# Block of gated memory attention and a feed-forward with product-key experts

A Trainium2 kernel in raw Bass, and a series of changes to it. Each change is traced through the code, then its result is given.

The kernel first turns and folds the weights: the tensor engine fills eight PSUM banks in rotation and the scalar engine copies them to SBUF. It then streams tiles of 128 rows through `pipeline`, where one trip of `body(a, f, g)` handles the attention of tile `a`, the expert scoring and selection of tile `f = a - 1`, and the output sum of tile `g = a - 2`. Sync loads and stores rows, gpsimd computes inverse deviations and key sums, the tensor engine runs matmuls and transposes, the scalar engine evaluates `Exp` and `Silu` and evicts PSUM, and the vector engine does the rest. Several PSUM banks hold two operands side by side, for example `t_ps` with `sk_ps`, `v_ps` with `y_ps`, and `mem_ps` with `at_ps`. Counting semaphores that are never reset order the engines, each wait naming the count that its producers must have reached.

## The inputs

The reference program's inputs, by name, type and shape:

~~~text
L0_attn_hidden_states: float32 [8, 2048, 256]
L0_attn_w_q: float32 [256, 256]
L0_attn_w_k: float32 [256, 256]
L0_attn_w_v: float32 [256, 256]
L0_attn_w_o: float32 [256, 256]
L0_attn_gate: float32 [1]
L0_attn_memory: float32 [256, 256]
L0_attn_memory_norm: float32 [256]
L0_ffn_W_up: float32 [1024, 256]
L0_ffn_W_down: float32 [256, 1024]
L0_ffn_W_q: float32 [512, 256]
L0_ffn_keys: float32 [4, 64, 2, 64]
L0_ffn_down_embed: float32 [1024, 256]
L0_ffn_up_embed: float32 [1024, 256]
~~~

## The kernel

This version passes the check below.

~~~python
import concourse.bass as bass
from concourse import mybir
from contextlib import ExitStack
def sandwich_kernel(nc, hidden, w_q, w_k, w_v, w_o, gate, memory, memory_norm,
                    W_up, W_down, W_rq, keys, down_embed, up_embed, out):
    fp32 = mybir.dt.float32
    ALU = mybir.AluOpType
    ACT = mybir.ActivationFunctionType
    AX = mybir.AxisListType
    BATCH, SEQ, D = hidden.shape
    P = 128
    DC = D // P
    TILES = BATCH * SEQ // P
    CHUNKS = SEQ // P
    INNER = W_up.shape[0]
    IC = INNER // P
    HEADS, NKEYS, SIDES, KDIM = keys.shape
    GROUPS = SIDES * HEADS
    EXPERTS = down_embed.shape[0]
    EC = EXPERTS // P
    XIN = EXPERTS // NKEYS
    TOP = 8
    HALF = 512
    LAST_IN = EXPERTS - 1
    LN_EPS = 1e-5
    EPS = 1e-6
    SLOTS = 4
    x_tiles = hidden.rearrange("b (c p) d -> p c b d", p=P)
    out_tiles = out.rearrange("b (c p) d -> p c b d", p=P)
    ctx = ExitStack()
    with ctx:
        def sb(name, shape, dt=fp32):
            return ctx.enter_context(nc.sbuf_tensor(name, shape, dt))
        def sem(name):
            return ctx.enter_context(nc.semaphore(name))
        keys_in = sb("keys_in", [NKEYS, HEADS, SIDES, KDIM])
        row_in = sb("row_in", [1, 1 + D])
        wqT, wkT, woT, memT = (sb(n, [P, DC, D]) for n in ("wqT", "wkT", "woT", "memT"))
        wvo = sb("wvo", [P, DC, D])
        mem_x = sb("mem_x", [P, DC, D + 1])
        wupT = sb("wupT", [P, DC, INNER])
        deT = sb("deT", [P, DC, EXPERTS])
        wdownT = sb("wdownT", [P, IC, D])
        ue = sb("ue", [P, EC, D])
        keysT = sb("keysT", [KDIM, GROUPS, NKEYS])
        route = sb("route", [P, DC, GROUPS * NKEYS])
        ident = sb("ident", [P, P])
        causal = sb("causal", [P, P])
        ones_row = sb("ones_row", [1, P])
        minus_half = sb("minus_half", [P, 1])
        ln_eps = sb("ln_eps", [P, 1])
        gates = sb("gates", [P, 2])
        gtmp = sb("gtmp", [P, 4])
        x_in = sb("x_in", [P, SLOTS, D])
        x_mid = sb("x_mid", [P, SLOTS, D])
        x_out = sb("x_out", [P, D])
        stats = sb("stats", [P, 4, 6])
        mv = sb("mv", [P, 4, 2])
        var_eps = sb("var_eps", [P, 4])
        rstd = sb("rstd", [P, 4])
        xn1, xn2, ln_o, ln_y, mix = (sb(n, [P, D]) for n in ("xn1", "xn2", "ln_o", "ln_y", "mix"))
        xn1T, xn2T = (sb(n, [P, DC, P]) for n in ("xn1T", "xn2T"))
        eqk = sb("eqk", [P, 2 * DC, P])
        sig = sb("sig", [P, 2 * DC, P])
        z_add = sb("z_add", [P, DC])
        v_one = sb("v_one", [P, D + 1])
        sk_nat = sb("sk_nat", [P, D])
        at = sb("at", [P, P])
        dens = sb("dens", [P, 2])
        rden = sb("rden", [P, 2])
        coef = sb("coef", [P, 2])
        state = sb("state", [P, BATCH, DC, D + 1])
        scores = sb("scores", [P, GROUPS, NKEYS])
        top = sb("top", [P, GROUPS, TOP])
        x_key = sb("x_key", [P, HEADS, TOP], mybir.dt.uint32)
        clamped = sb("clamped", [P, HEADS, TOP])
        cand = sb("cand", [P, HEADS, TOP, TOP])
        best = sb("best", [P, HEADS, TOP])
        neg_max = sb("neg_max", [P, HEADS])
        NC = HEADS * TOP * TOP
        cdif = sb("cdif", [P, NC + HEADS * TOP])
        cmask = sb("cmask", [P, HEADS, TOP, TOP])
        zsum = sb("zsum", [P, HEADS])
        rz = sb("rz", [P, HEADS])
        z_last = sb("z_last", [P, NC])
        w_last = sb("w_last", [P, 1])
        down = sb("down", [P, EXPERTS])
        sums = sb("sums", [P, HEADS, XIN, NKEYS])
        prob = sb("prob", [P, HEADS, EXPERTS])
        wexp = sb("wexp", [P, HEADS, EXPERTS])
        wsum = sb("wsum", [P, EXPERTS])
        hT = sb("hT", [P, IC, P])
        gT = sb("gT", [P, EC, P])
        wq_in, wk_in, wv_in, wo_in, mem_in = (
            sums[:, :, :, :].rearrange("p h x y -> p (h x y)")[:, n * DC * D:(n + 1) * DC * D].rearrange("p (c n) -> p c n", n=D)
            for n in range(5))
        wup_in = wexp[:, 0:2, :].rearrange("p h n -> p (h n)").rearrange("p (c n) -> p c n", n=D)
        wdown_in = wexp[:, 2:4, :].rearrange("p h n -> p (h n)").rearrange("p (c n) -> p c n", n=INNER)
        de_in = prob[:, 0:2, :].rearrange("p h n -> p (h n)").rearrange("p (c n) -> p c n", n=D)
        wrq_in = prob[0:KDIM, 2:4, :].rearrange("p h n -> p (h n)").rearrange("p (c n) -> p c n", n=D)
        bank = [ctx.enter_context(nc.psum_tensor(f"bank{n}", [P, HALF], fp32)) for n in range(8)]
        t_ps = bank[0][:, 0:D]
        sk_ps = bank[0][:, D:2 * D]
        qk_ps = bank[1]
        v_ps = bank[2][:, 0:D]
        y_ps = bank[2][:, D:2 * D]
        mem_ps = bank[3][:, 0:D + 1]
        at_ps = bank[3][:, HALF - P:HALF]
        num_ps = bank[4][:, 0:D + 1]
        ds_ps = bank[5]
        even_ps, odd_ps = bank[6], bank[7]
        s_w = sem("weights_in")
        s_const = sem("constants_ready")
        s_set_ps = sem("setup_in_psum")
        s_set_sb = sem("setup_evicted")
        s_gate = sem("gate_steps")
        s_mem_x = sem("memory_norm_in")
        s_x = sem("x_loaded")
        s_stored = sem("x_stored")
        (s_xn1, s_xn1T_ps, s_xn1T, s_qk_ps, s_eqk, s_emin, s_sig, s_v_ps, s_v, s_sk_ps, s_sk, s_at_ps, s_at,
         s_mem_ps, s_num_ps, s_ds_ps, s_state, s_dens, s_rden, s_coef, s_mix_mem, s_mix, s_ln_o, s_xmid) = (
            sem(n) for n in (
                "xn1_ready", "xn1T_in_psum", "xn1T_ready", "qk_in_psum", "exp_qk_ready", "exp_capped", "sigma_ready",
                "v_in_psum", "v_ready", "sk_in_psum", "sk_ready", "scores_in_psum", "scores_masked", "mem_in_psum",
                "num_in_psum", "state_add_in_psum", "state_ready", "denominators", "denominators_inverted",
                "coefficients", "mix_memory_part", "mix_ready", "mix_normed", "x_mid_ready"))
        (s_xn2, s_xn2T_ps, s_xn2T, s_sc_ps, s_sc, s_top, s_xkey, s_clamped, s_cand, s_best, s_negm, s_cdif, s_cexp,
         s_cm1, s_cm2, s_zsum, s_rz, s_pe, s_zlast, s_d_ps, s_d, s_sum, s_prob, s_sel, s_zexp, s_u_ps) = (
            sem(n) for n in (
                "xn2_ready", "xn2T_in_psum", "xn2T_ready", "route_scores_in_psum", "route_scores_ready", "top_keys",
                "x_key_ready", "clamped_ready", "candidates_ready", "best_ready", "neg_max_ready", "differences_ready",
                "cand_exp_ready", "cand_mask_best", "cand_mask_clamped", "softmax_sums", "softmax_inverses",
                "cand_prob_ready", "last_expert_in_ready", "down_halves_in_psum", "down_halves_ready",
                "head_sums_ready", "head_probs_ready", "head_selected", "head_inputs_ready", "up_halves_in_psum"))
        (s_hT, s_wexp, s_wlast, s_w2, s_w1, s_wsum, s_g_ps, s_gT, s_y_ps, s_ln_y, s_out) = (
            sem(n) for n in (
                "hidden_halves_ready", "head_weights_ready", "last_expert_weight", "head_pairs_added", "heads_added",
                "expert_weights_ready", "expert_weights_T_in_psum", "expert_weights_T_ready", "y_in_psum",
                "y_normed", "x_out_ready"))
        LN_X, LN_O, LN_M, LN_Y = range(4)
        s_stats = [sem(f"ln_stats_{n}") for n in ("x", "o", "mid", "y")]
        s_mv = [sem(f"ln_moments_{n}") for n in ("x", "o", "mid", "y")]
        s_veps = [sem(f"ln_var_eps_{n}") for n in ("x", "o", "mid", "y")]
        s_rstd = [sem(f"ln_rstd_{n}") for n in ("x", "o", "mid", "y")]
        def wait(eng, s, value):
            if not isinstance(value, int) or value > 0:
                eng.wait_ge(s, value)
        def alone(eng):
            eng.wait_ge(s_const, 1)
        def pipeline(eng, body):
            body(0, None, None)
            body(1, 0, None)
            body(2, 1, 0)
            with eng.Fori(3, TILES) as i:
                body(i, i - 1, i - 2)
            body(None, TILES - 1, TILES - 2)
            body(None, None, TILES - 1)
        def slot(t):
            return t % SLOTS if isinstance(t, int) else t & (SLOTS - 1)
        def seq_of(t):
            return t % BATCH if isinstance(t, int) else t & (BATCH - 1)
        def chunk_of(t):
            return t // BATCH if isinstance(t, int) else (t >> (BATCH.bit_length() - 1)) & (CHUNKS - 1)
        def square_blocks(w):
            return [w[:, rc, dc * P:(dc + 1) * P] for dc in range(DC) for rc in range(DC)]
        def tall_blocks(w, dc, half):
            return [w[:, rc, dc * P:(dc + 1) * P] for rc in range(4 * half, 4 * half + 4)]
        turned = [(square_blocks(w_in), wT[:, :, :].rearrange("p c n -> p (c n)"))
                  for w_in, wT in ((wo_in, woT), (mem_in, memT), (wq_in, wqT), (wk_in, wkT))]
        for w_in, wT in ((wup_in, wupT), (de_in, deT)):
            turned += [(tall_blocks(w_in, dc, half), wT[:, dc, half * HALF:(half + 1) * HALF])
                       for dc in range(DC) for half in range(2)]
        for pair in range(IC // 2):
            turned.append(([wdown_in[:, dc, ic * P:(ic + 1) * P] for ic in (2 * pair, 2 * pair + 1) for dc in range(DC)],
                           wdownT[:, 2 * pair:2 * pair + 2, :].rearrange("p c n -> p (c n)")))
        TURNED = len(turned)
        SET_KEYS, SET_WVO, SET_MEM, SET_ROUTE, SET_GATE = TURNED, TURNED + 1, TURNED + 2, TURNED + 3, TURNED + 3 + DC
        SET_ALL = SET_GATE + 1
        LOADS = 12
        block = ctx.enter_context(nc.Block())
        @block.sync
        def _(sp):
            for dst, src in ((wo_in, w_o), (mem_in, memory), (wq_in, w_q), (wk_in, w_k), (wv_in, w_v),
                             (wup_in, W_up), (de_in, down_embed), (wdown_in, W_down), (ue, up_embed)):
                sp.dma_start(dst[:, :, :], src.rearrange("(c p) n -> p c n", p=P)).then_inc(s_w, 16)
            sp.dma_start(wrq_in[:, :, :], W_rq.rearrange("(g n) d -> n g d", n=KDIM)).then_inc(s_w, 16)
            sp.dma_start(keys_in[:, :, :, :], keys.rearrange("h k s n -> k h s n")).then_inc(s_w, 16)
            sp.dma_start(row_in[:, 0:1], gate.rearrange("(a n) -> a n", a=1)).then_inc(s_w, 16)
            sp.dma_start(row_in[:, 1:1 + D], memory_norm.rearrange("(a n) -> a n", a=1)).then_inc(s_mem_x, 16)
            for dc in range(DC):
                sp.dma_start(mem_x[:, dc, D:D + 1],
                             memory_norm[dc * P:(dc + 1) * P].rearrange("(p a) -> p a", a=1)).then_inc(s_mem_x, 16)
            def load(t):
                wait(sp, s_xmid, t - SLOTS + 1)
                wait(sp, s_x, 16 * t)
                alone(sp)
                sp.dma_start(x_in[:, slot(t), :], x_tiles[:, chunk_of(t), seq_of(t), :]).then_inc(s_x, 16)
            def store(t):
                sp.wait_ge(s_out, t + 1)
                alone(sp)
                sp.dma_start(out_tiles[:, chunk_of(t), seq_of(t), :], x_out[:, :]).then_inc(s_stored, 16)
            AHEAD = 2
            for t in range(2 + AHEAD):
                load(t)
            with sp.Fori(2, TILES - AHEAD) as i:
                load(i + AHEAD)
                store(i - 2)
            for t in range(TILES - AHEAD - 2, TILES):
                store(t)
            sp.wait_ge(s_stored, 16 * TILES)
        @block.gpsimd
        def _(pool):
            nc.gpsimd.memset(ident[:, :], 0.0).then_inc(s_const, 1)
            nc.gpsimd.memset(causal[:, :], 1.0).then_inc(s_const, 1)
            nc.gpsimd.memset(minus_half[:, :], -0.5).then_inc(s_const, 1)
            nc.gpsimd.memset(ln_eps[:, :], LN_EPS).then_inc(s_const, 1)
            nc.gpsimd.memset(ones_row[:, :], 1.0).then_inc(s_const, 1)
            nc.gpsimd.memset(v_one[:, D:D + 1], 1.0).then_inc(s_const, 1)
            for b in range(BATCH):
                nc.gpsimd.memset(state[:, b, :, :], 0.0).then_inc(s_state, 1)
            pool.wait_ge(s_const, 6)
            nc.gpsimd.affine_select(out=ident[:, :], in_=ident[:, :], compare_op=ALU.not_equal, fill=1.0, base=0,
                                    pattern=[[-1, P]], channel_multiplier=1).then_inc(s_const, 1)
            nc.gpsimd.affine_select(out=causal[:, :], in_=causal[:, :], compare_op=ALU.is_ge, fill=0.0, base=0,
                                    pattern=[[1, P]], channel_multiplier=-1).then_inc(s_const, 1)
            pool.wait_ge(s_const, 8)
            def inverse_std(n, t):
                pool.wait_ge(s_mv[n], t + 1)
                nc.gpsimd.tensor_tensor(var_eps[:, n:n + 1], mv[:, n, 1:2], ln_eps[:, :], ALU.add).then_inc(s_veps[n], 1)
                pool.wait_ge(s_veps[n], t + 1)
                nc.gpsimd.tensor_tensor(rstd[:, n:n + 1], var_eps[:, n:n + 1], minus_half[:, :], ALU.pow).then_inc(s_rstd[n], 1)
            def body(a, f, g):
                if a is not None:
                    inverse_std(LN_X, a)
                if f is not None:
                    pool.wait_ge(s_sc, f + 1)
                    for h in range(HEADS):
                        wait(pool, s_sel, HEADS * f - HEADS + h + 1)
                        wait(pool, s_prob, HEADS * f - HEADS + h + 1)
                        nc.gpsimd.tensor_tensor(
                            sums[:, h, :, :],
                            scores[:, h, 0:XIN].unsqueeze(2).broadcast_to([P, XIN, NKEYS]),
                            scores[:, HEADS + h, :].unsqueeze(1).broadcast_to([P, XIN, NKEYS]),
                            ALU.add).then_inc(s_sum, 1)
                if a is not None:
                    inverse_std(LN_O, a)
                if g is not None:
                    inverse_std(LN_Y, g)
                if a is not None:
                    inverse_std(LN_M, a)
            pipeline(pool, body)
        @block.tensor
        def _(pe):
            pe.wait_ge(s_const, 8)
            pe.wait_ge(s_w, 16 * LOADS)
            pe.wait_ge(s_mem_x, 16 * (1 + DC))
            def setup_bank(n):
                wait(pe, s_set_sb, n - 7)
                return bank[n % 8]
            for n, (blocks, _) in enumerate(turned):
                b = setup_bank(n)
                for k, w in enumerate(blocks):
                    last = nc.tensor.transpose(b[:, k * P:(k + 1) * P], w, ident[:, :])
                last.then_inc(s_set_ps, 1)
            b = setup_bank(SET_KEYS)
            for side in range(SIDES):
                for h in range(HEADS):
                    g = side * HEADS + h
                    last = nc.tensor.transpose(b[0:KDIM, g * NKEYS:(g + 1) * NKEYS], keys_in[:, h, side, :],
                                               ident[0:NKEYS, 0:NKEYS])
            last.then_inc(s_set_ps, 1)
            pe.wait_ge(s_set_sb, 2)
            for n, lhs in ((SET_WVO, wv_in), (SET_MEM, memT)):
                b = setup_bank(n)
                for dc in range(DC):
                    for mc in range(DC):
                        last = nc.tensor.matmul(b[:, dc * D:(dc + 1) * D], lhs[:, mc, dc * P:(dc + 1) * P], woT[:, mc, :],
                                                start=(mc == 0), stop=(mc == DC - 1))
                last.then_inc(s_set_ps, 1)
            pe.wait_ge(s_set_sb, SET_KEYS + 1)
            for dc in range(DC):
                b = setup_bank(SET_ROUTE + dc)
                for g in range(GROUPS):
                    last = nc.tensor.matmul(b[:, g * NKEYS:(g + 1) * NKEYS], wrq_in[:, g, dc * P:(dc + 1) * P],
                                            keysT[:, g, :], start=True, stop=True)
                last.then_inc(s_set_ps, 1)
            nc.tensor.matmul(setup_bank(SET_GATE)[:, 0:1 + D], ones_row[:, :], row_in[:, :],
                             start=True, stop=True).then_inc(s_set_ps, 1)
            pe.wait_ge(s_set_sb, SET_ALL)
            pe.wait_ge(s_gate, 6)
            def body(a, f, g):
                if f is not None:
                    pe.wait_ge(s_xn2, f + 1)
                    wait(pe, s_xn1T, f + 1)
                    wait(pe, s_sk, f + 1)
                    for c in range(DC):
                        last = nc.tensor.transpose(t_ps[:, c * P:(c + 1) * P], xn2[:, c * P:(c + 1) * P], ident[:, :])
                    last.then_inc(s_xn2T_ps, 1)
                if a is not None:
                    pe.wait_ge(s_xn1, a + 1)
                    wait(pe, s_xn2T, a)
                    for c in range(DC):
                        last = nc.tensor.transpose(t_ps[:, c * P:(c + 1) * P], xn1[:, c * P:(c + 1) * P], ident[:, :])
                    last.then_inc(s_xn1T_ps, 1)
                if f is not None:
                    pe.wait_ge(s_xn2T, f + 1)
                    wait(pe, s_hT, 2 * f)
                    for c in range(DC):
                        last = nc.tensor.matmul(even_ps[:, :], xn2T[:, c, :], route[:, c, :], start=(c == 0), stop=(c == DC - 1))
                    last.then_inc(s_sc_ps, 1)
                    for half in range(2):
                        if half:
                            pe.wait_ge(s_sc, f + 1)
                        for c in range(DC):
                            last = nc.tensor.matmul((odd_ps, even_ps)[half][:, :], xn2T[:, c, :],
                                                    deT[:, c, half * HALF:(half + 1) * HALF],
                                                    start=(c == 0), stop=(c == DC - 1))
                        last.then_inc(s_d_ps, 1)
                if a is not None:
                    pe.wait_ge(s_xn1T, a + 1)
                    wait(pe, s_sig, a)
                    for side, w in enumerate((wqT, wkT)):
                        for ec in range(DC):
                            col = (side * DC + ec) * P
                            for c in range(DC):
                                last = nc.tensor.matmul(qk_ps[:, col:col + P], w[:, c, ec * P:(ec + 1) * P], xn1T[:, c, :],
                                                        start=(c == 0), stop=(c == DC - 1))
                    last.then_inc(s_qk_ps, 1)
                    wait(pe, s_v, a)
                    wait(pe, s_ln_y, a - 2)
                    for c in range(DC):
                        last = nc.tensor.matmul(v_ps, xn1T[:, c, :], wvo[:, c, :], start=(c == 0), stop=(c == DC - 1))
                    last.then_inc(s_v_ps, 1)
                    pe.wait_ge(s_sig, a + 1)
                    wait(pe, s_sk, a)
                    for c in range(DC):
                        last = nc.tensor.transpose(sk_ps[:, c * P:(c + 1) * P], sig[:, DC + c, :], ident[:, :])
                    last.then_inc(s_sk_ps, 1)
                    wait(pe, s_at, a)
                    wait(pe, s_mix_mem, a)
                    for c in range(DC):
                        last = nc.tensor.matmul(at_ps, sig[:, DC + c, :], sig[:, c, :], start=(c == 0), stop=(c == DC - 1))
                    last.then_inc(s_at_ps, 1)
                if g is not None:
                    pe.wait_ge(s_wsum, g + 1)
                    for half in range(2):
                        if f is not None:
                            pe.wait_ge(s_d, 2 * f + 1 + half)
                        for k in range(4):
                            e = 4 * half + k
                            last = nc.tensor.transpose((odd_ps, even_ps)[half][:, k * P:(k + 1) * P],
                                                       wsum[:, e * P:(e + 1) * P], ident[:, :])
                        last.then_inc(s_g_ps, 1)
                if a is not None:
                    b = seq_of(a)
                    pe.wait_ge(s_at, a + 1)
                    for c in range(DC):
                        last = nc.tensor.matmul(mem_ps, sig[:, c, :], mem_x[:, c, :], start=(c == 0), stop=(c == DC - 1))
                    last.then_inc(s_mem_ps, 1)
                    pe.wait_ge(s_state, a + 1)
                    wait(pe, s_mix, a)
                    pe.wait_ge(s_v, a + 1)
                    for c in range(DC):
                        nc.tensor.matmul(num_ps, sig[:, c, :], state[:, b, c, :], start=(c == 0), stop=False)
                    nc.tensor.matmul(num_ps, at[:, :], v_one[:, :], start=False, stop=True).then_inc(s_num_ps, 1)
                    pe.wait_ge(s_sk, a + 1)
                    pe.wait_ge(s_state, BATCH + a)
                    for c in range(DC):
                        last = nc.tensor.matmul(ds_ps[:, c * D:(c + 1) * D], sk_nat[:, c * P:(c + 1) * P], v_one[:, 0:D],
                                                start=True, stop=True)
                    last.then_inc(s_ds_ps, 1)
                if f is not None:
                    for half in range(2):
                        if g is not None:
                            pe.wait_ge(s_gT, 2 * g + 1 + half)
                        else:
                            pe.wait_ge(s_d, 2 * f + 1 + half)
                        for k in range(4):
                            ic = 4 * half + k
                            for c in range(DC):
                                last = nc.tensor.matmul((odd_ps, even_ps)[half][:, k * P:(k + 1) * P],
                                                        wupT[:, c, ic * P:(ic + 1) * P], xn2T[:, c, :],
                                                        start=(c == 0), stop=(c == DC - 1))
                        last.then_inc(s_u_ps, 1)
                if g is not None:
                    pe.wait_ge(s_hT, 2 * g + 2)
                    pe.wait_ge(s_gT, 2 * g + 2)
                    wait(pe, s_ln_y, g)
                    for ic in range(IC):
                        nc.tensor.matmul(y_ps, hT[:, ic, :], wdownT[:, ic, :], start=(ic == 0), stop=False)
                    for e in range(EC):
                        last = nc.tensor.matmul(y_ps, gT[:, e, :], ue[:, e, :], start=False, stop=(e == EC - 1))
                    last.then_inc(s_y_ps, 1)
            pipeline(pe, body)
        @block.scalar
        def _(act):
            for n, (_, dst) in enumerate(turned):
                act.wait_ge(s_set_ps, n + 1)
                nc.scalar.copy(dst, bank[n % 8][:, :]).then_inc(s_set_sb, 1)
            act.wait_ge(s_set_ps, SET_KEYS + 1)
            nc.scalar.copy(keysT[:, :, :], bank[SET_KEYS % 8][0:KDIM, :].rearrange("p (g n) -> p g n", n=NKEYS)).then_inc(s_set_sb, 1)
            act.wait_ge(s_set_ps, SET_WVO + 1)
            nc.scalar.copy(wvo[:, :, :], bank[SET_WVO % 8][:, :].rearrange("p (c n) -> p c n", n=D)).then_inc(s_set_sb, 1)
            act.wait_ge(s_set_ps, SET_MEM + 1)
            nc.scalar.copy(mem_x[:, :, 0:D], bank[SET_MEM % 8][:, :].rearrange("p (c n) -> p c n", n=D)).then_inc(s_set_sb, 1)
            for dc in range(DC):
                act.wait_ge(s_set_ps, SET_ROUTE + dc + 1)
                nc.scalar.copy(route[:, dc, :], bank[(SET_ROUTE + dc) % 8][:, :]).then_inc(s_set_sb, 1)
            act.wait_ge(s_set_ps, SET_GATE + 1)
            nc.scalar.activation(gtmp[:, 0:1], bank[SET_GATE % 8][:, 0:1], ACT.Exp, scale=-1.0).then_inc(s_set_sb, 1)
            def body(a, f, g):
                def up_silu(half):
                    act.wait_ge(s_u_ps, 2 * g + 1 + half)
                    wait(act, s_y_ps, g)
                    nc.scalar.activation(hT[:, 4 * half:4 * half + 4, :].rearrange("p c n -> p (c n)"),
                                         (odd_ps, even_ps)[half][:, :], ACT.Silu).then_inc(s_hT, 1)
                def head_silu(h):
                    act.wait_ge(s_zexp, HEADS * g + h + 1)
                    nc.scalar.activation(wexp[:, h, :], wexp[:, h, :], ACT.Silu).then_inc(s_wexp, 1)
                def down_copy(half):
                    act.wait_ge(s_d_ps, 2 * f + 1 + half)
                    wait(act, s_sel, HEADS * f)
                    wait(act, s_zlast, f)
                    nc.scalar.copy(down[:, half * HALF:(half + 1) * HALF], (odd_ps, even_ps)[half][:, :]).then_inc(s_d, 1)
                def gT_copy(half):
                    act.wait_ge(s_g_ps, 2 * g + 1 + half)
                    wait(act, s_y_ps, g)
                    nc.scalar.copy(gT[:, 4 * half:4 * half + 4, :].rearrange("p c n -> p (c n)"),
                                   (odd_ps, even_ps)[half][:, :]).then_inc(s_gT, 1)
                def head_prob(h):
                    act.wait_ge(s_sum, HEADS * f + h + 1)
                    act.wait_ge(s_negm, f + 1)
                    wait(act, s_zexp, HEADS * f - HEADS + h + 1)
                    nc.scalar.activation(prob[:, h, :], sums[:, h, :, :].rearrange("p x y -> p (x y)"), ACT.Exp,
                                         bias=neg_max[:, h:h + 1]).then_inc(s_prob, 1)
                if f is not None:
                    act.wait_ge(s_xn2T_ps, f + 1)
                    wait(act, s_u_ps, 2 * f)
                    nc.scalar.copy(xn2T[:, :, :].rearrange("p c n -> p (c n)"), t_ps).then_inc(s_xn2T, 1)
                if g is not None:
                    up_silu(0)
                    up_silu(1)
                if a is not None:
                    act.wait_ge(s_xn1T_ps, a + 1)
                    wait(act, s_v_ps, a)
                    nc.scalar.copy(xn1T[:, :, :].rearrange("p c n -> p (c n)"), t_ps).then_inc(s_xn1T, 1)
                if g is not None:
                    head_silu(0)
                if f is not None:
                    act.wait_ge(s_sc_ps, f + 1)
                    wait(act, s_sum, HEADS * f)
                    wait(act, s_xkey, f)
                    nc.scalar.copy(scores[:, :, :].rearrange("p g n -> p (g n)"), even_ps[:, :]).then_inc(s_sc, 1)
                if g is not None:
                    head_silu(1)
                if f is not None:
                    down_copy(0)
                if g is not None:
                    head_silu(2)
                if f is not None:
                    down_copy(1)
                if g is not None:
                    head_silu(3)
                    act.wait_ge(s_zlast, g + 1)
                    wait(act, s_wsum, g)
                    nc.scalar.activation(z_last[:, :], z_last[:, :], ACT.Silu, accum_out=w_last[:, :]).then_inc(s_wlast, 1)
                if a is not None:
                    act.wait_ge(s_qk_ps, a + 1)
                    wait(act, s_sig, a)
                    nc.scalar.activation(eqk[:, :, :].rearrange("p c n -> p (c n)"), qk_ps[:, :], ACT.Exp).then_inc(s_eqk, 1)
                    act.wait_ge(s_v_ps, a + 1)
                    wait(act, s_ds_ps, a)
                    nc.scalar.copy(v_one[:, 0:D], v_ps).then_inc(s_v, 1)
                if f is not None:
                    act.wait_ge(s_cdif, 2 * f + 2)
                    nc.scalar.activation(cdif[:, :], cdif[:, :], ACT.Exp).then_inc(s_cexp, 1)
                if a is not None:
                    act.wait_ge(s_sk_ps, a + 1)
                    wait(act, s_ds_ps, a)
                    nc.scalar.copy(sk_nat[:, :], sk_ps).then_inc(s_sk, 1)
                if f is not None:
                    head_prob(0)
                if g is not None:
                    gT_copy(0)
                if f is not None:
                    head_prob(1)
                if g is not None:
                    gT_copy(1)
                if f is not None:
                    head_prob(2)
                    head_prob(3)
            pipeline(act, body)
        @block.vector
        def _(dve):
            dve.wait_ge(s_set_sb, SET_ALL)
            nc.vector.reduce_sum(gtmp[:, 2:3], bank[SET_GATE % 8][:, 1:1 + D], axis=AX.X).then_inc(s_gate, 1)
            nc.vector.tensor_scalar(gtmp[:, 1:2], gtmp[:, 0:1], 1.0, None, ALU.add).then_inc(s_gate, 1)
            dve.wait_ge(s_gate, 2)
            nc.vector.reciprocal(gtmp[:, 0:1], gtmp[:, 1:2]).then_inc(s_gate, 1)
            nc.vector.tensor_scalar(gtmp[:, 3:4], gtmp[:, 2:3], EPS, None, ALU.is_ge).then_inc(s_gate, 1)
            dve.wait_ge(s_gate, 4)
            nc.vector.tensor_tensor(gates[:, 0:1], gtmp[:, 0:1], gtmp[:, 3:4], ALU.mult).then_inc(s_gate, 1)
            nc.vector.tensor_scalar(gates[:, 1:2], gtmp[:, 0:1], -1.0, 1.0, ALU.mult, ALU.add).then_inc(s_gate, 1)
            dve.wait_ge(s_gate, 6)
            dve.wait_ge(s_const, 8)
            def moments(n, src, t):
                wait(dve, s_mv[n], t)
                alone(dve)
                nc.vector.bn_stats(stats[:, n, :], src).then_inc(s_stats[n], 1)
                dve.wait_ge(s_stats[n], t + 1)
                alone(dve)
                nc.vector.bn_aggr(mv[:, n, :], stats[:, n, :]).then_inc(s_mv[n], 1)
            def normed(n, dst, src, t, done):
                dve.wait_ge(s_rstd[n], t + 1)
                nc.vector.tensor_scalar(dst, src, mv[:, n, 0:1], rstd[:, n:n + 1], ALU.subtract, ALU.mult).then_inc(done, 1)
            def per_head(x, width):
                return x.unsqueeze(2).broadcast_to([P, HEADS, width])
            def body(a, f, g):
                if a is not None:
                    dve.wait_ge(s_x, 16 * (a + 1))
                    wait(dve, s_xn1, a)
                    moments(LN_X, x_in[:, slot(a), :], a)
                if f is not None:
                    wait(dve, s_xn2T_ps, f)
                    normed(LN_M, xn2[:, :], x_mid[:, slot(f), :], f, s_xn2)
                if a is not None:
                    wait(dve, s_xn1T_ps, a)
                    normed(LN_X, xn1[:, :], x_in[:, slot(a), :], a, s_xn1)
                if g is not None:
                    dve.wait_ge(s_wexp, HEADS * g + HEADS)
                    nc.vector.tensor_tensor(wexp[:, 0:2, :], wexp[:, 0:2, :], wexp[:, 2:4, :], ALU.add).then_inc(s_w2, 1)
                    dve.wait_ge(s_w2, g + 1)
                    wait(dve, s_g_ps, 2 * g)
                    nc.vector.tensor_tensor(wsum[:, :], wexp[:, 0, :], wexp[:, 1, :], ALU.add).then_inc(s_w1, 1)
                    dve.wait_ge(s_w1, g + 1)
                    dve.wait_ge(s_wlast, g + 1)
                    nc.vector.tensor_tensor(wsum[:, LAST_IN:], wsum[:, LAST_IN:], w_last[:, :], ALU.add).then_inc(s_wsum, 1)
                if f is not None:
                    dve.wait_ge(s_sc, f + 1)
                    wait(dve, s_cand, f)
                    alone(dve)
                    for n in range(GROUPS):
                        last = nc.vector.max(top[:, n, :], scores[:, n, :])
                    last.then_inc(s_top, 1)
                    dve.wait_ge(s_top, f + 1)
                    wait(dve, s_clamped, f)
                    alone(dve)
                    for h in range(HEADS):
                        last = nc.vector.max_index(x_key[:, h, :], top[:, h, :], scores[:, h, :])
                    last.then_inc(s_xkey, 1)
                    wait(dve, s_cm1, f)
                    nc.vector.tensor_tensor(cand[:, :, :, :],
                                            top[:, 0:HEADS, :].unsqueeze(3).broadcast_to([P, HEADS, TOP, TOP]),
                                            top[:, HEADS:, :].unsqueeze(2).broadcast_to([P, HEADS, TOP, TOP]),
                                            ALU.add).then_inc(s_cand, 1)
                    dve.wait_ge(s_xkey, f + 1)
                    wait(dve, s_cm2, f)
                    nc.vector.tensor_scalar(clamped[:, :, :], x_key[:, :, :], float(XIN), None, ALU.is_ge).then_inc(s_clamped, 1)
                    dve.wait_ge(s_cand, f + 1)
                    wait(dve, s_sel, HEADS * f)
                    alone(dve)
                    for h in range(HEADS):
                        last = nc.vector.max(best[:, h, :], cand[:, h, :, :].rearrange("p x y -> p (x y)"))
                    last.then_inc(s_best, 1)
                    dve.wait_ge(s_best, f + 1)
                    wait(dve, s_prob, HEADS * f)
                    nc.vector.tensor_scalar(neg_max[:, :], best[:, :, 0], -1.0, None, ALU.mult).then_inc(s_negm, 1)
                    flat = cand[:, :, :, :].rearrange("p h x y -> p h (x y)")
                    wait(dve, s_pe, f)
                    wait(dve, s_zsum, f)
                    nc.vector.tensor_tensor(cdif[:, 0:NC].rearrange("p (h n) -> p h n", h=HEADS), flat,
                                            per_head(best[:, :, 0], TOP * TOP), ALU.subtract).then_inc(s_cdif, 1)
                    nc.vector.tensor_tensor(cdif[:, NC:].rearrange("p (h n) -> p h n", h=HEADS), best[:, :, :],
                                            per_head(best[:, :, 0], TOP), ALU.subtract).then_inc(s_cdif, 1)
                    nc.vector.tensor_tensor(cmask[:, :, :, :].rearrange("p h x y -> p h (x y)"), flat,
                                            per_head(best[:, :, TOP - 1], TOP * TOP), ALU.is_ge).then_inc(s_cm1, 1)
                    dve.wait_ge(s_cm1, f + 1)
                    dve.wait_ge(s_clamped, f + 1)
                    nc.vector.tensor_tensor(cmask[:, :, :, :], cmask[:, :, :, :],
                                            clamped[:, :, :].unsqueeze(3).broadcast_to([P, HEADS, TOP, TOP]),
                                            ALU.mult).then_inc(s_cm2, 1)
                if a is not None:
                    dve.wait_ge(s_eqk, a + 1)
                    nc.vector.tensor_scalar(eqk[:, :, :], eqk[:, :, :], 1.0, None, ALU.min).then_inc(s_emin, 1)
                    dve.wait_ge(s_emin, a + 1)
                    wait(dve, s_num_ps, a)
                    dve.wait_ge(s_state, BATCH + a)
                    nc.vector.scalar_tensor_tensor(sig[:, 0:DC, :], qk_ps[:, 0:D].rearrange("p (c n) -> p c n", n=P), 0.0,
                                                   eqk[:, 0:DC, :], ALU.max, ALU.add)
                    for c in range(DC):
                        last = nc.vector.scalar_tensor_tensor(sig[:, DC + c, :], qk_ps[:, D + c * P:D + (c + 1) * P], 0.0,
                                                              eqk[:, DC + c, :], ALU.max, ALU.add,
                                                              accum_out=z_add[:, c:c + 1])
                    last.then_inc(s_sig, 1)
                if f is not None:
                    dve.wait_ge(s_cexp, f + 1)
                    wait(dve, s_rz, f)
                    nc.vector.reduce_sum(zsum[:, :], cdif[:, NC:].rearrange("p (h n) -> p h n", h=HEADS), axis=AX.X).then_inc(s_zsum, 1)
                    dve.wait_ge(s_cm2, f + 1)
                    nc.vector.tensor_tensor(cmask[:, :, :, :].rearrange("p h x y -> p (h x y)"),
                                            cmask[:, :, :, :].rearrange("p h x y -> p (h x y)"), cdif[:, 0:NC],
                                            ALU.mult).then_inc(s_pe, 1)
                    dve.wait_ge(s_zsum, f + 1)
                    wait(dve, s_zexp, HEADS * f)
                    nc.vector.reciprocal(rz[:, :], zsum[:, :]).then_inc(s_rz, 1)
                    dve.wait_ge(s_d, 2 * f + 2)
                    dve.wait_ge(s_rz, f + 1)
                    dve.wait_ge(s_pe, f + 1)
                    wait(dve, s_wlast, f)
                    nc.vector.scalar_tensor_tensor(z_last[:, :].rearrange("p (h n) -> p h n", h=HEADS),
                                                   cmask[:, :, :, :].rearrange("p h x y -> p h (x y)"), down[:, LAST_IN:],
                                                   per_head(rz[:, :], TOP * TOP), ALU.mult, ALU.mult).then_inc(s_zlast, 1)
                    def select(h):
                        dve.wait_ge(s_sum, HEADS * f + h + 1)
                        wait(dve, s_w1, f)
                        nc.vector.scalar_tensor_tensor(wexp[:, h, :], sums[:, h, :, :].rearrange("p x y -> p (x y)"),
                                                       best[:, h, TOP - 1:TOP], down[:, :],
                                                       ALU.is_ge, ALU.mult).then_inc(s_sel, 1)
                    def weigh(h):
                        dve.wait_ge(s_sel, HEADS * f + h + 1)
                        dve.wait_ge(s_prob, HEADS * f + h + 1)
                        nc.vector.scalar_tensor_tensor(wexp[:, h, :], wexp[:, h, :], rz[:, h:h + 1], prob[:, h, :],
                                                       ALU.mult, ALU.mult).then_inc(s_zexp, 1)
                    select(0)
                if a is not None:
                    dve.wait_ge(s_at_ps, a + 1)
                    wait(dve, s_num_ps, a)
                    nc.vector.tensor_tensor(at[:, :], at_ps, causal[:, :], ALU.mult).then_inc(s_at, 1)
                if f is not None:
                    select(1)
                    weigh(0)
                    select(2)
                    weigh(1)
                if a is not None:
                    b = seq_of(a)
                    dve.wait_ge(s_ds_ps, a + 1)
                    dve.wait_ge(s_sig, a + 1)
                    dve.wait_ge(s_state, BATCH + a)
                    nc.vector.tensor_tensor(state[:, b, :, D:D + 1], state[:, b, :, D:D + 1], z_add[:, :].unsqueeze(2), ALU.add)
                    nc.vector.tensor_tensor(state[:, b, :, 0:D], state[:, b, :, 0:D],
                                            ds_ps[:, :].rearrange("p (c n) -> p c n", n=D), ALU.add).then_inc(s_state, 1)
                    dve.wait_ge(s_mem_ps, a + 1)
                    dve.wait_ge(s_num_ps, a + 1)
                    nc.vector.tensor_scalar(dens[:, 0:1], mem_ps[:, D:D + 1], EPS, None, ALU.max).then_inc(s_dens, 1)
                    nc.vector.tensor_scalar(dens[:, 1:2], num_ps[:, D:D + 1], EPS, None, ALU.max).then_inc(s_dens, 1)
                    dve.wait_ge(s_dens, 2 * a + 2)
                    nc.vector.reciprocal(rden[:, :], dens[:, :]).then_inc(s_rden, 1)
                    dve.wait_ge(s_rden, a + 1)
                    nc.vector.tensor_tensor(coef[:, :], rden[:, :], gates[:, :], ALU.mult).then_inc(s_coef, 1)
                    dve.wait_ge(s_coef, a + 1)
                    wait(dve, s_ln_o, a)
                    nc.vector.tensor_scalar(mix[:, :], mem_ps[:, 0:D], coef[:, 0:1], None, ALU.mult).then_inc(s_mix_mem, 1)
                    dve.wait_ge(s_mix_mem, a + 1)
                    nc.vector.scalar_tensor_tensor(mix[:, :], num_ps[:, 0:D], coef[:, 1:2], mix[:, :],
                                                   ALU.mult, ALU.add).then_inc(s_mix, 1)
                    dve.wait_ge(s_mix, a + 1)
                    moments(LN_O, mix[:, :], a)
                if f is not None:
                    select(3)
                    weigh(2)
                if a is not None:
                    wait(dve, s_xmid, a)
                    normed(LN_O, ln_o[:, :], mix[:, :], a, s_ln_o)
                if f is not None:
                    weigh(3)
                if a is not None:
                    dve.wait_ge(s_ln_o, a + 1)
                    wait(dve, s_out, a - SLOTS + 2)
                    nc.vector.tensor_tensor(x_mid[:, slot(a), :], x_in[:, slot(a), :], ln_o[:, :], ALU.add).then_inc(s_xmid, 1)
                    dve.wait_ge(s_xmid, a + 1)
                    wait(dve, s_xn2, a)
                    moments(LN_M, x_mid[:, slot(a), :], a)
                if g is not None:
                    dve.wait_ge(s_y_ps, g + 1)
                    wait(dve, s_ln_y, g)
                    moments(LN_Y, y_ps, g)
                    wait(dve, s_out, g)
                    normed(LN_Y, ln_y[:, :], y_ps, g, s_ln_y)
                    dve.wait_ge(s_ln_y, g + 1)
                    wait(dve, s_stored, 16 * g)
                    nc.vector.tensor_tensor(x_out[:, :], x_mid[:, slot(g), :], ln_y[:, :], ALU.add).then_inc(s_out, 1)
            pipeline(dve, body)
_INS = ["L0_attn_hidden_states", "L0_attn_w_q", "L0_attn_w_k", "L0_attn_w_v", "L0_attn_w_o", "L0_attn_gate",
        "L0_attn_memory", "L0_attn_memory_norm", "L0_ffn_W_up", "L0_ffn_W_down", "L0_ffn_W_q", "L0_ffn_keys",
        "L0_ffn_down_embed", "L0_ffn_up_embed"]
def kernel(**inputs):
    import numpy as _np
    import concourse.bacc as _bacc
    from concourse.bass_utils import run_bass_kernel_spmd as _run
    nc = _bacc.Bacc("TRN2", target_bir_lowering=False, num_devices=1)
    arrays, args = {}, []
    for name in _INS:
        a = _np.ascontiguousarray(inputs[name])
        arrays[f"in_{name}_dram"] = a
        args.append(nc.dram_tensor(f"in_{name}_dram", a.shape, mybir.dt.from_np(a.dtype), kind="ExternalInput").ap())
    shape = inputs["L0_attn_hidden_states"].shape
    args.append(nc.dram_tensor("out_0_dram", shape, mybir.dt.float32, kind="ExternalOutput").ap())
    sandwich_kernel(nc, *args)
    r = _run(nc, [arrays], core_ids=[0])
    return r.results[0]["out_0_dram"]
~~~

## The check

Each version is built for the chip and then run in the instruction-level simulator with its race detector on. The run must end, and the outputs must be finite and agree with the reference within bounds. A version can fail by a data race (a PSUM bank conflict among them), a semaphore race, a deadlock, NaN or inf, wrong values, a read of memory that it has not written, or a refusal by the build. The simulator fills memory that was never written with NaN and refuses most reads of bytes that still belong to an earlier tile.

## Change 1, to the kernel above

~~~diff
--- before.py
+++ after.py
@@ -492,8 +492,9 @@
             pipeline(act, body)
         @block.vector
         def _(dve):
+            dve.wait_ge(s_set_ps, SET_ALL)
+            nc.vector.reduce_sum(gtmp[:, 2:3], bank[SET_GATE % 8][:, 1:1 + D], axis=AX.X).then_inc(s_gate, 1)
             dve.wait_ge(s_set_sb, SET_ALL)
-            nc.vector.reduce_sum(gtmp[:, 2:3], bank[SET_GATE % 8][:, 1:1 + D], axis=AX.X).then_inc(s_gate, 1)
             nc.vector.tensor_scalar(gtmp[:, 1:2], gtmp[:, 0:1], 1.0, None, ALU.add).then_inc(s_gate, 1)
             dve.wait_ge(s_gate, 2)
             nc.vector.reciprocal(gtmp[:, 0:1], gtmp[:, 1:2]).then_inc(s_gate, 1)
~~~

The vector engine's `reduce_sum` over the gate bank now waits for `s_set_ps` at `SET_ALL` and comes before the wait on `s_set_sb`. Two things are to be checked: whether `reduce_sum` and the scalar engine's `Exp` never access `bank[SET_GATE % 8]` at the same time, and whether `s_set_ps` at `SET_ALL` guarantees that the gate matmul has finished.

`turned` has 4 square entries, 8 tall ones and 4 pairs, so `TURNED` is 16, `SET_GATE` is 21 and `SET_ALL` is 22; `bank[SET_GATE % 8]` is bank 5. The scalar engine's `Exp` reads column 0 of it after `act.wait_ge(s_set_ps, SET_GATE + 1)`, a wait for 22. `reduce_sum` reads columns 1 to 256 after `dve.wait_ge(s_set_ps, SET_ALL)`, also 22. One increment releases both. The line that would put the vector engine behind the scalar engine, `dve.wait_ge(s_set_sb, SET_ALL)`, now comes after `reduce_sum`, and the scalar engine's setup waits on nothing that the vector engine signals. The two reads can run together on 128 partitions of one bank. Two engines reading one bank and quadrant at once collide even at different columns, so this place fails.

For the second place, each of the 22 bank fills adds 1 to `s_set_ps` on its last tensor-engine instruction, and matmuls complete in program order. The gate matmul is the twenty-second, so the data is complete; only the two readers are unordered.

Verdict: it fails with a data race.

Result: the version failed with a data race.

~~~text
PsumBankConflict: PSUM bank conflict (core 0): Activation READ(bank5) and the earlier DVE READ(bank5) both use PSUM bank 5, partitions 0-31, and nothing orders them: the earlier instruction is DVE instruction #1 and engine Activation is only synchronized with DVE instructions through #0. Two engines may not access one 2048-byte PSUM bank within the same 32-partition quadrant at the same time, reads included and whether or not their bytes overlap (here partitions 0-127 on DVE and 0-127 on Activation): the bank is one single-ported RAM per partition and the hardware does not arbitrate. On trn2 the NEFF runs to completion and NRT reports TRAINIUM_NC_ERROR_TYPE_PSUM_COLLISION (NRT_EXEC_COMPLETED_WITH_ERR, code 1004), a colliding read can return corrupted data and a colliding Activation or DVE write is mostly dropped; measured for every pairing of a PE write, an Activation read or write and a DVE read or write in one block, clean across quadrants and across banks. Order the two with a semaphore wait, or put them on different banks. (neuron-cc's scheduler fences such pairs, in a pass concourse does not run; Tile serializes the accesses to each PSUM bank.)
[cut]
~~~

## Change 2, to the kernel above

~~~diff
--- before.py
+++ after.py
@@ -292,7 +292,6 @@
                 if f is not None:
                     pe.wait_ge(s_xn2, f + 1)
                     wait(pe, s_xn1T, f + 1)
-                    wait(pe, s_sk, f + 1)
                     for c in range(DC):
                         last = nc.tensor.transpose(t_ps[:, c * P:(c + 1) * P], xn2[:, c * P:(c + 1) * P], ident[:, :])
                     last.then_inc(s_xn2T_ps, 1)
@@ -327,7 +326,6 @@
                                                         start=(c == 0), stop=(c == DC - 1))
                     last.then_inc(s_qk_ps, 1)
                     wait(pe, s_v, a)
-                    wait(pe, s_ln_y, a - 2)
                     for c in range(DC):
                         last = nc.tensor.matmul(v_ps, xn1T[:, c, :], wvo[:, c, :], start=(c == 0), stop=(c == DC - 1))
                     last.then_inc(s_v_ps, 1)
@@ -337,7 +335,6 @@
                         last = nc.tensor.transpose(sk_ps[:, c * P:(c + 1) * P], sig[:, DC + c, :], ident[:, :])
                     last.then_inc(s_sk_ps, 1)
                     wait(pe, s_at, a)
-                    wait(pe, s_mix_mem, a)
                     for c in range(DC):
                         last = nc.tensor.matmul(at_ps, sig[:, DC + c, :], sig[:, c, :], start=(c == 0), stop=(c == DC - 1))
                     last.then_inc(s_at_ps, 1)
~~~

Three tensor-engine waits are removed: `s_sk` before the `xn2` transposes, `s_ln_y` before the `v_ps` matmuls and `s_mix_mem` before the `at_ps` matmuls. Two things are to be checked: whether `s_xn2` at `f + 1` implies that `sk_ps` has been copied out of `bank[0]`, and whether `s_sig` at `a + 1` implies that the previous tile's `mem_ps` reads have ended.

`sk_ps` of tile `f` is copied by the scalar engine, which then raises `s_sk` to `f + 1`. In the body where `a` was this tile, the tensor engine passes `pe.wait_ge(s_sk, a + 1)` before the `ds_ps` matmuls. The vector engine awaits `s_ds_ps` at that count before it forms `mix`, then `ln_o`, `x_mid`, the `LN_M` moments and, one body later, `xn2`. `s_xn2` at `f + 1` thus stands behind the copy, and the transposes into `bank[0]` follow it.

`mem_ps` of tile `a - 1` is read for `dens` and for `mix`. The vector engine awaits `s_dens` at `2 * a + 2` and `s_mix_mem` at `a + 1`, with `a` then naming that tile, before going on to the next body. There it computes `sig`. `pe.wait_ge(s_sig, a + 1)` precedes the `at_ps` matmuls, so those reads have ended.

The removed `s_ln_y` wait guarded `y_ps` of tile `a - 3`. `dve.wait_ge(s_ln_y, g + 1)` ends that read in the body before `xn1` of tile `a`, and `pe.wait_ge(s_xn1, a + 1)` comes before `v_ps`.

Verdict: it passes the check.

Result: the version passed the check.

## Change 3, to the kernel above

~~~diff
--- before.py
+++ after.py
@@ -150,8 +150,7 @@
         def pipeline(eng, body):
             body(0, None, None)
             body(1, 0, None)
-            body(2, 1, 0)
-            with eng.Fori(3, TILES) as i:
+            with eng.Fori(2, TILES) as i:
                 body(i, i - 1, i - 2)
             body(None, TILES - 1, TILES - 2)
             body(None, None, TILES - 1)
@@ -192,7 +191,6 @@
                              memory_norm[dc * P:(dc + 1) * P].rearrange("(p a) -> p a", a=1)).then_inc(s_mem_x, 16)
             def load(t):
                 wait(sp, s_xmid, t - SLOTS + 1)
-                wait(sp, s_x, 16 * t)
                 alone(sp)
                 sp.dma_start(x_in[:, slot(t), :], x_tiles[:, chunk_of(t), seq_of(t), :]).then_inc(s_x, 16)
             def store(t):
@@ -516,16 +514,13 @@
             def per_head(x, width):
                 return x.unsqueeze(2).broadcast_to([P, HEADS, width])
             def body(a, f, g):
+                if f is not None:
+                    wait(dve, s_xn2T_ps, f)
+                    normed(LN_M, xn2[:, :], x_mid[:, slot(f), :], f, s_xn2)
                 if a is not None:
                     dve.wait_ge(s_x, 16 * (a + 1))
                     wait(dve, s_xn1, a)
                     moments(LN_X, x_in[:, slot(a), :], a)
-                if f is not None:
-                    wait(dve, s_xn2T_ps, f)
-                    normed(LN_M, xn2[:, :], x_mid[:, slot(f), :], f, s_xn2)
-                if a is not None:
-                    wait(dve, s_xn1T_ps, a)
-                    normed(LN_X, xn1[:, :], x_in[:, slot(a), :], a, s_xn1)
                 if g is not None:
                     dve.wait_ge(s_wexp, HEADS * g + HEADS)
                     nc.vector.tensor_tensor(wexp[:, 0:2, :], wexp[:, 0:2, :], wexp[:, 2:4, :], ALU.add).then_inc(s_w2, 1)
@@ -535,6 +530,9 @@
                     dve.wait_ge(s_w1, g + 1)
                     dve.wait_ge(s_wlast, g + 1)
                     nc.vector.tensor_tensor(wsum[:, LAST_IN:], wsum[:, LAST_IN:], w_last[:, :], ALU.add).then_inc(s_wsum, 1)
+                if a is not None:
+                    wait(dve, s_xn1T_ps, a)
+                    normed(LN_X, xn1[:, :], x_in[:, slot(a), :], a, s_xn1)
                 if f is not None:
                     dve.wait_ge(s_sc, f + 1)
                     wait(dve, s_cand, f)
~~~

The loop in `pipeline` starts at 2, `load` loses its `s_x` wait, and the vector engine writes `xn2` first and `xn1` after the `wsum` additions. Two things are to be checked: whether `s_x` at `16 * (a + 1)` still proves that tile `a` has landed, and whether the `s_wexp` count awaited before `xn1` can be reached without that `xn1`.

`load` adds 16 to `s_x` per tile, and sync starts with loads 0 to 3. For these, `wait(sp, s_xmid, t - SLOTS + 1)` has values -3 to 0 and emits nothing, and `alone(sp)` asks only for `s_const` at 1. Four transfers, worth 64 increments, are in flight on one semaphore. The vector engine's first `dve.wait_ge(s_x, 16 * (a + 1))` asks for 16. The Trainium skill's "DMA: Bandwidth & Descriptors" page says that each engine that a transfer uses, 16 for these 128-partition tiles, posts its own 1 and that a later transfer's increments can fill an earlier one's count. Fifteen from load 0 and one from load 1 reach 16 with part of tile 0 missing.

The second place is also broken. At `a = 2`, the vector engine awaits `s_wexp` at 4 before `xn1`. `head_silu(0)` stands behind the scalar engine's wait for `s_xn1T_ps` at 3; the tensor engine's transpose for that awaits `s_xn1` at 3, raised only by this `xn1`. That circle closes in the third body, while the `s_x` wait opens the first body and is met first.

Verdict: it fails with a semaphore race.

Result: the version failed with a semaphore race.

~~~text
SemaphoreRace: DVE (I-1015) waits for semaphore $106 x_loaded >= 16, which can be met by SP (I-68) (incremented it to 16) and also by SP (I-74) (incremented it to 64): on hardware the wait may pass after either.
~~~

## Change 4, to the kernel above

~~~diff
--- before.py
+++ after.py
@@ -223,10 +223,10 @@
                                     pattern=[[-1, P]], channel_multiplier=1).then_inc(s_const, 1)
             nc.gpsimd.affine_select(out=causal[:, :], in_=causal[:, :], compare_op=ALU.is_ge, fill=0.0, base=0,
                                     pattern=[[1, P]], channel_multiplier=-1).then_inc(s_const, 1)
-            pool.wait_ge(s_const, 8)
+            pool.wait_ge(s_const, 7)
             def inverse_std(n, t):
                 pool.wait_ge(s_mv[n], t + 1)
-                nc.gpsimd.tensor_tensor(var_eps[:, n:n + 1], mv[:, n, 1:2], ln_eps[:, :], ALU.add).then_inc(s_veps[n], 1)
+                nc.gpsimd.tensor_scalar(var_eps[:, n:n + 1], mv[:, n, 1:2], LN_EPS, None, ALU.add).then_inc(s_veps[n], 1)
                 pool.wait_ge(s_veps[n], t + 1)
                 nc.gpsimd.tensor_tensor(rstd[:, n:n + 1], var_eps[:, n:n + 1], minus_half[:, :], ALU.pow).then_inc(s_rstd[n], 1)
             def body(a, f, g):
@@ -251,7 +251,7 @@
             pipeline(pool, body)
         @block.tensor
         def _(pe):
-            pe.wait_ge(s_const, 8)
+            pe.wait_ge(s_const, 7)
             pe.wait_ge(s_w, 16 * LOADS)
             pe.wait_ge(s_mem_x, 16 * (1 + DC))
             def setup_bank(n):
~~~

The gpsimd and tensor engines wait for `s_const` at 7 instead of 8, and `inverse_std` adds `LN_EPS` as an immediate through `tensor_scalar`. Two things are to be checked: whether `s_const` at 7 guarantees that `ident` is complete before the first transpose reads it, and whether the gpsimd `tensor_scalar` writes the same `var_eps` as the `ln_eps` addition did.

`s_const` receives six memset increments, and `pool.wait_ge(s_const, 6)` keeps both `affine_select` instructions behind them. The one on `ident` is issued before the one on `causal`. Each gpsimd core works through its instructions in order, and an instruction completes when all eight cores are done, so `ident` completes first and its increment is the seventh. `pe.wait_ge(s_const, 7)` therefore passes only with `ident` finished. Apart from its own `affine_select`, `causal` is read by the vector engine alone, which still has `dve.wait_ge(s_const, 8)`.

`ln_eps` was a `[P, 1]` fp32 column filled with `LN_EPS`, and `tensor_tensor` added it to `mv[:, n, 1:2]`. The `tensor_scalar` adds the same `LN_EPS`, 1e-5, to the same input with `ALU.add` and writes the same `var_eps[:, n:n + 1]`. It still raises `s_veps[n]` by 1, and `pool.wait_ge(s_veps[n], t + 1)` still precedes the `ALU.pow`. That instruction also reads `minus_half`, whose memset is among the six already awaited, so gpsimd's own wait for 7 leaves no operand of `inverse_std` unfinished.

Verdict: it passes the check.

Result: the version passed the check.
